# A change to a kernel

A Trainium2 kernel in raw Bass. Each change is traced through the code before it is run; then its result is given, and at the end why.

## The inputs

From the reference program:

~~~python
kernel_name = 'mk_adaln_d1_jaxref_r4_969ac7'
_drawn_inputs = setup_inputs
def setup_inputs(seed: int=0):
    np.random.seed(seed)
    _w = jnp.asarray
    def _L0_attn_setup():
        import jax, jax.numpy as jnp
        import numpy as np
        HIDDEN = 512
        NUM_HEADS = 16
        HEAD_DIM = HIDDEN // NUM_HEADS
        RANK = 64
        BATCH = 1
        SEQ = 512
        key = jax.random.key(seed)
        k1, k2, k3, k4, k5 = jax.random.split(key, 5)
        s_in = 0.02
        return {'hidden_states': jax.random.normal(k1, (BATCH, SEQ, HIDDEN), jnp.float32), 'Wq': jax.random.normal(k2, (RANK, HIDDEN), jnp.float32) * s_in, 'Wk': jax.random.normal(k3, (RANK, HIDDEN), jnp.float32) * s_in, 'Wv': jax.random.normal(k4, (HIDDEN, HIDDEN), jnp.float32) * s_in, 'Wo': jax.random.normal(k5, (HIDDEN, HIDDEN), jnp.float32) * s_in}
    _L0_attn_in = _L0_attn_setup()
    def _L0_ffn_setup():
        import math
        import jax, jax.numpy as jnp
        import numpy as np
        DIM = 512
        RANK = 8
        B, T = (4, 1024)
        def _orthogonal(key, n):
            a = jax.random.normal(key, (n, n), dtype=jnp.float32)
            q, r = jnp.linalg.qr(a)
            q = q * jnp.sign(jnp.diagonal(r))[None, :]
            return q
        key = jax.random.key(seed)
        kx, kf = jax.random.split(key)
        x = jax.random.normal(kx, (B, T, DIM), dtype=jnp.float32)
        fkeys = jax.random.split(kf, RANK)
        factors = jnp.stack([_orthogonal(fkeys[r], DIM) * (r + 1) ** (-0.5) for r in range(RANK)])
        bias = jnp.zeros((DIM,), dtype=jnp.float32)
        return {'x': x, 'factors': factors, 'bias': bias}
    _L0_ffn_in = _L0_ffn_setup()
    _L0_c = _w((lambda *s: np.random.randn(*s).astype(np.float32) * 0.05)(4, 512))
    _L0_wmod = _w((lambda *s: np.random.randn(*s).astype(np.float32) * 0.05)(512, 6 * 512) * 512 ** (-0.5))
    _d = {'L0_attn_hidden_states': _L0_attn_in['hidden_states'], 'L0_attn_Wq': _L0_attn_in['Wq'], 'L0_attn_Wk': _L0_attn_in['Wk'], 'L0_attn_Wv': _L0_attn_in['Wv'], 'L0_attn_Wo': _L0_attn_in['Wo'], 'L0_ffn_factors': _L0_ffn_in['factors'], 'L0_ffn_bias': _L0_ffn_in['bias'], 'L0_c': _L0_c, 'L0_wmod': _L0_wmod}
    _x0 = _d['L0_attn_hidden_states']
    _d['L0_attn_hidden_states'] = jax.random.normal(jax.random.fold_in(jax.random.key(seed), 1), (4, 1024, 512), dtype=_x0.dtype)
    del _x0
    return _d
def setup_inputs(seed=0):
    import zlib
    import numpy as np
    out = dict(_drawn_inputs(seed))
    spreads = {'L0_ffn_bias': (0.0, 0.877)}
    factors = {'L0_attn_Wq': 7.96, 'L0_attn_Wk': 7.449, 'L0_attn_Wv': 7.243, 'L0_attn_Wo': 7.234}
    for name, (base, spread) in spreads.items():
        noise = np.random.default_rng([zlib.crc32(name.encode()), seed]).standard_normal(out[name].shape)
        drawn = base * np.exp(spread * noise) if base else spread * noise
        out[name] = jnp.asarray(drawn.astype(out[name].dtype))
    for name, factor in factors.items():
        out[name] = (out[name] * factor).astype(out[name].dtype)
    return out
~~~

## The kernel

This version passes the check below. Parts that the changes do not touch are left out, as marked.

~~~python
from contextlib import ExitStack
import concourse.bass as bass
from concourse import mybir
F32 = mybir.dt.float32
F32R = mybir.dt.float32r
ACT = mybir.ActivationFunctionType
ALU = mybir.AluOpType
AX_X = mybir.AxisListType.X
P = 128
EPS = 1e-5
GATE_STEPS = 4
GATE_FLOOR = 0.25
SA, CA, GA, SB, CB, GB = range(6)
def adaln_block(nc, x, wqk_t, wv, wo_t, factors, bias, c_t, wmod, out):
    tokens, D = x.shape
    B = c_t.shape[1] // (D // P)
    C = D // P
    TB = tokens // B // P
    T = tokens // P
    PAIRS, PB = T // 2, TB // 2
    KEYS = TB * P
    R = wqk_t.shape[1] // 2
    NF = factors.shape[0]
    HALF = TB // 2
    NS = 3
# ... lines 26 to 29 left out
    gate_rows = nc.dram_tensor("gate_rows", [2, B, D], F32, kind="Internal").ap()
    with ExitStack() as ctx:
        def sb(name, shape, dt=F32, stack=ctx):
            return stack.enter_context(nc.sbuf_tensor(name, shape, dt))
        def bank(name, columns=D):
            return ctx.enter_context(nc.psum_tensor(name, [P, columns], F32))
        def sem(name):
            return ctx.enter_context(nc.semaphore(name))
# ... lines 38 to 56 left out
        bias_bc = sb("bias_bc", [P, D])
        wvo_hi = sb("wvo_hi", [P, C, D], F32R)
        wvo_lo = sb("wvo_lo", [P, C, D], F32R)
        wqk_hi = sb("wqk_hi", [P, C, 2 * R], F32R)
        wqk_lo = sb("wqk_lo", [P, C, 2 * R], F32R)
        xn = sb("xn", [P, D])
# ... lines 63 to 65 left out
        qk_hi = sb("qk_hi", [P, PB, 2 * P], F32R)
        qk_lo = sb("qk_lo", [P, PB, 2 * P], F32R)
        k_both = sb("k_both", [P, 2 * PB, 2 * P], F32R)
# ... lines 69 to 76 stand in the diff
            wmod_1 = sb("wmod_1", [P, C, 2 * D], F32, setup)
            wmod_2 = sb("wmod_2", [P, C, 2 * D], F32, setup)
# ... lines 79 to 84 stand in the diff
        v_hi = sb("v_hi", [P, 2 * TB, D], F32R)
# ... lines 86 to 101 stand in the diff
        ps_v = bank("ps_v")
# ... lines 103 to 118 stand in the diff
        mod_acc = sem("mod_acc")
        rows_done = sem("rows_done")
        mod_tps = sem("mod_tps")
        mod_t_done = sem("mod_t_done")
        wvo_acc, wvo_hi_done, wvo_lo_done = sem("wvo_acc"), sem("wvo_hi_done"), sem("wvo_lo_done")
        wqk_hi_done, wqk_lo_done = sem("wqk_hi_done"), sem("wqk_lo_done")
        f_added, f_hi_done, f_lo_done = sem("f_added"), sem("f_hi_done"), sem("f_lo_done")
        sp_passed, dve_passed, pool_passed = sem("sp_passed"), sem("dve_passed"), sem("pool_passed")
        stats1_done, mv1_done, ve1_done, rstd1_done, nmr1_done = (
            sem(n) for n in ("stats1_done", "mv1_done", "ve1_done", "rstd1_done", "nmr1_done"))
        xn_done, xt_ps, h_f_done, h_hi_done, h_lo_done = (
            sem(n) for n in ("xn_done", "xt_ps", "h_f_done", "h_hi_done", "h_lo_done"))
        v_acc, v_hi_done, v_lo_done = sem("v_acc"), sem("v_hi_done"), sem("v_lo_done")
        qk_acc, qk_hi_done, qk_lo_done, k_hi_done, k_lo_done = (
            sem(n) for n in ("qk_acc", "qk_hi_done", "qk_lo_done", "k_hi_done", "k_lo_done"))
        qs_hi_done, qs_lo_done = sem("qs_hi_done"), sem("qs_lo_done")
        s_acc, max_done, exp_done = sem("s_acc"), sem("max_done"), sem("exp_done")
        pt_ps, pt_hi_done, pt_lo_done, o_acc = (
            sem(n) for n in ("pt_ps", "pt_hi_done", "pt_lo_done", "o_acc"))
        rden_done, attn_done, x1_done = sem("rden_done"), sem("attn_done"), sem("x1_done")
        stats2_done, mv2_done, ve2_done, rstd2_done, nmr2_done = (
            sem(n) for n in ("stats2_done", "mv2_done", "ve2_done", "rstd2_done", "nmr2_done"))
        x2n_done, h2_ps, h2_f_done, h2_hi_done, h2_lo_done = (
            sem(n) for n in ("x2n_done", "h2_ps", "h2_f_done", "h2_hi_done", "h2_lo_done"))
        y_acc, ffn_done, gated_done, y_done = sem("y_acc"), sem("ffn_done"), sem("gated_done"), sem("y_done")
# ... lines 144 to 146 left out
        def wait_alone(eng, passed, semaphore, value):
            eng.wait_ge(semaphore, value)
            eng.sem_inc(passed, 1)
        def batch_of(pair):
            return (pair >> 2) & (B - 1)
# ... lines 152 to 155 left out
        def _(sp):
            def load_x(pair):
                if not isinstance(pair, int) or pair > 0:
                    wait_alone(sp, sp_passed, x_loaded, pair * 16)
                slot = (pair & (2 * PB - 1)) * 2
                sp.dma_start(x_ring[:, bass.ds(slot, 2), :], x_pairs[pair]).then_inc(x_loaded, 16)
            def store_pair(pair):
                wait_alone(sp, sp_passed, y_done, 2 * pair + 2)
                if not isinstance(pair, int) or pair > 0:
# ... lines 165 to 194 stand in the diff
                load_x(pair + 2 * PB)
            turn_over(0)
            with sp.Fori(1, PAIRS - 2 * PB) as pair:
                turn_over(pair)
            with sp.Fori(PAIRS - 2 * PB, PAIRS - 1) as pair:
                store_pair(pair)
            last = PAIRS - 1
            for u in range(2):
                sp.wait_ge(y_done, 2 * last + u + 1)
                sp.dma_start(out_pairs[last][:, u], x_ring[:, 2 * TB - 2 + u, :]).then_inc(last_stored, 16)
            sp.wait_ge(y_stored, last * 16)
            sp.wait_ge(last_stored, 32)
        @block.tensor
        def _(pe):
            def three(acc, a, b, first, last):
                (a_hi, a_lo), (b_hi, b_lo) = a, b
                nc.tensor.matmul(acc, a_hi, b_lo, start=first, stop=False)
                nc.tensor.matmul(acc, a_lo, b_hi, start=False, stop=False)
                return nc.tensor.matmul(acc, a_hi, b_hi, start=False, stop=last)
            def transposes(acc, source, n, base=0):
                for i in range(n):
                    last = nc.tensor.transpose(acc[:, P * i:P * (i + 1)],
# ... lines 217 to 224 stand in the diff
                last.then_inc(mod_acc, 1)
            def modulation_columns(vectors):
# ... lines 227 to 233 stand in the diff
                pe.wait_ge(xn_done, q + 1)
                wait(pe, h_f_done, q)
                transposes(ps_t[1], xn, C).then_inc(xt_ps, 1)
            def project_values(q, u):
                pe.wait_ge(h_lo_done, q + 1)
                wait(pe, v_lo_done, q)
                for k in range(C):
                    h = [part[:, k, P * u:P * (u + 1)] for part in (h_hi, h_lo)]
                    last = three(ps_v[:], h, (wvo_hi[:, k, :], wvo_lo[:, k, :]), k == 0, k == C - 1)
                last.then_inc(v_acc, 1)
            def project_qk(pair):
                wait(pe, qk_lo_done, pair)
                for k in range(C):
                    last = three(ps_qk[:, 0:2 * P], (wqk_hi[:, k, :], wqk_lo[:, k, :]),
                                 (h_hi[:, k, :], h_lo[:, k, :]), k == 0, k == C - 1)
                last.then_inc(qk_acc, 1)
            def scores(t, u, pair):
                pe.wait_ge(qs_hi_done, pair + 1)
                pe.wait_ge(qs_lo_done, pair + 1)
                pe.wait_ge(k_hi_done, (pair >> 2) * PB + PB)
                pe.wait_ge(k_lo_done, (pair >> 2) * PB + PB)
                wait(pe, exp_done, t)
                first = ((pair >> 2) & 1) * PB
                for n in range(2):
                    keys = k_both[:, bass.ds(first + 2 * n, 2), :]
                    acc = ps_s[:, D * n:D * (n + 1)]
                    nc.tensor.matmul(acc, qs_lo[:, P * u:P * (u + 1)], keys, start=True, stop=False)
                    last = nc.tensor.matmul(acc, qs_hi[:, P * u:P * (u + 1)], keys, start=False, stop=True)
                last.then_inc(s_acc, 1)
            def transpose_probs(t, prep):
                pe.wait_ge(exp_done, t + 1)
                wait(pe, h2_f_done, t - 1)
                transposes(ps_t[0], probs, HALF).then_inc(pt_ps, 1)
                if prep:
                    pe.wait_ge(h_f_done, t + TB + 1)
                wait(pe, pt_lo_done, 2 * t)
                transposes(ps_t[1], probs, HALF, HALF).then_inc(pt_ps, 1)
            def transpose_h2(t):
# ... lines 272 to 284 stand in the diff
            def feed_forward(t):
                pe.wait_ge(h2_lo_done, t + 1)
                wait(pe, ffn_done, t)
                for k in range(C):
# ... lines 289 to 349 stand in the diff
            step(PAIRS - PB - 1, 0)
            step(PAIRS - PB - 1, 1, next_x=False)
            with pe.Fori(PAIRS - PB, PAIRS - 1) as g:
                for u in range(2):
# ... lines 354 to 359 stand in the diff
        @block.scalar
        def _(act):
            def rounded(to, source):
                return nc.scalar.activation(to, source, ACT.Identity)
            def modulate(to, source, b, v):
                for k in range(C):
                    last = nc.scalar.activation(to[:, k, :], source[:, P * k:P * (k + 1)], ACT.Identity,
                                                scale=mod_t[:, b, v + 1, k:k + 1], bias=mod_t[:, b, v, k:k + 1])
                return last
            def normalize_x(q, u):
                act.wait_ge(nmr1_done, q + 1)
                wait(act, xt_ps, q)
                nc.scalar.activation(xn[:], x_ring[:, q & (2 * TB - 1), :], ACT.Identity,
                                     scale=rstd1[:, u:u + 1], bias=nmr1[:, u:u + 1]).then_inc(xn_done, 1)
            def modulate_x(q, b):
                act.wait_ge(xt_ps, q + 1)
                wait(act, h_lo_done, q)
                modulate(h_f, ps_t[1], b, 0).then_inc(h_f_done, 1)
            def values(q):
                act.wait_ge(v_acc, q + 1)
                rounded(v_hi[:, q & (2 * TB - 1), :], ps_v[:]).then_inc(v_hi_done, 1)
            def qk(pair):
                act.wait_ge(qk_acc, pair + 1)
                rounded(qk_hi[:, pair & (PB - 1), :], ps_qk[:, 0:2 * P]).then_inc(qk_hi_done, 1)
                rounded(k_both[0:R, pair & (2 * PB - 1), :], ps_qk[R:2 * R, 0:2 * P]).then_inc(k_hi_done, 1)
            def pair_q(pair):
                act.wait_ge(qk_hi_done, pair + 1)
                wait(act, s_acc, 2 * pair)
                source = full(qk_hi[0:R, pair & (PB - 1), :])
                rounded(qs_hi[0:R, :], source)
                rounded(qs_hi[R:2 * R, :], source).then_inc(qs_hi_done, 1)
# ... lines 391 to 394 left out
            def probs_parts(t):
                for half in range(2):
                    act.wait_ge(pt_ps, 2 * t + half + 1)
                    rounded(pt_hi[:, HALF * half:HALF * (half + 1), :],
                            ps_t[half][:]).then_inc(pt_hi_done, 1)
            def normalize_x1(t, u):
                act.wait_ge(nmr2_done, t + 1)
                wait(act, h2_ps, t)
                nc.scalar.activation(x2n[:], x_ring[:, t & (2 * TB - 1), :], ACT.Identity,
                                     scale=rstd2[:, u:u + 1], bias=nmr2[:, u:u + 1]).then_inc(x2n_done, 1)
            def modulate_x1(t, b):
# ... lines 406 to 420 stand in the diff
                    exponentials(t + 1, 1 - u)
                    if u == 0 and not last_pair:
# ... lines 423 to 459 stand in the diff
            step(PAIRS - PB - 1, 0, next_norm=False)
            step(PAIRS - PB - 1, 1, next_x=False, next_norm=False)
            with act.Fori(PAIRS - PB, PAIRS - 1) as g:
                for u in range(2):
# ... lines 464 to 469 stand in the diff
            def rest(to, whole, hi):
                return nc.vector.tensor_tensor(to, whole, full(hi), ALU.subtract)
            def x_stats(q, u):
                nc.vector.bn_stats(stats1[:, u, :], x_ring[:, q & (2 * TB - 1), :]).then_inc(stats1_done, 1)
                wait_alone(dve, dve_passed, stats1_done, q + 1)
                nc.vector.bn_aggr(mv1[:, u, :], stats1[:, u, :]).then_inc(mv1_done, 1)
            def h_parts(q, pair, u):
                dve.wait_ge(h_f_done, q + 1)
                wait(dve, qk_acc, pair)
                here = slice(P * u, P * (u + 1))
                nc.vector.tensor_copy(h_hi[:, :, here], h_f[:]).then_inc(h_hi_done, 1)
                dve.wait_ge(h_hi_done, q + 1)
                rest(h_lo[:, :, here], h_f[:], h_hi[:, :, here]).then_inc(h_lo_done, 1)
            def values(q):
                dve.wait_ge(v_hi_done, q + 1)
                slot = q & (2 * TB - 1)
                rest(v_lo[:, slot, :], ps_v[:], v_hi[:, slot, :]).then_inc(v_lo_done, 1)
            def qk(pair):
                dve.wait_ge(qk_hi_done, pair + 1)
                slot = pair & (PB - 1)
                dve.wait_ge(k_hi_done, pair + 1)
                rest(qk_lo[:, slot, :], ps_qk[:, 0:2 * P], qk_hi[:, slot, :]).then_inc(qk_lo_done, 1)
                dve.wait_ge(qk_lo_done, pair + 1)
                nc.vector.tensor_copy(k_both[R:2 * R, pair & (2 * PB - 1), :],
                                      full(qk_lo[R:2 * R, slot, :])).then_inc(k_lo_done, 1)
            def pair_q(pair):
                dve.wait_ge(qk_lo_done, pair + 1)
                wait(dve, s_acc, 2 * pair)
                source = full(qk_lo[0:R, pair & (PB - 1), :])
# ... lines 499 to 510 left out
            def h2_parts(t):
                dve.wait_ge(h2_f_done, t + 1)
                nc.vector.tensor_copy(h2_hi[:], h2_f[:]).then_inc(h2_hi_done, 1)
                dve.wait_ge(h2_hi_done, t + 1)
                rest(h2_lo[:], h2_f[:], h2_hi[:]).then_inc(h2_lo_done, 1)
            def add_attention(t, u, b):
# ... lines 517 to 520 left out
                nc.vector.scalar_tensor_tensor(out=attn[:], in0=ps_o[:], scalar=rden[:, u:u + 1],
                                               in1=gates[:, 0, b, :], op0=ALU.mult,
                                               op1=ALU.mult).then_inc(attn_done, 1)
                dve.wait_ge(attn_done, t + 1)
                tile = x_ring[:, t & (2 * TB - 1), :]
                nc.vector.tensor_tensor(tile, attn[:], tile, ALU.add).then_inc(x1_done, 1)
                wait_alone(dve, dve_passed, x1_done, t + 1)
                nc.vector.bn_stats(stats2[:, u, :], tile).then_inc(stats2_done, 1)
                wait_alone(dve, dve_passed, stats2_done, t + 1)
                nc.vector.bn_aggr(mv2[:, u, :], stats2[:, u, :]).then_inc(mv2_done, 1)
            def ffn_out(t):
                dve.wait_ge(y_acc, t + 1)
# ... lines 533 to 560 stand in the diff
            dve.wait_ge(silu_steps, 1)
            nc.vector.reciprocal(silu_den[:], silu_den[:]).then_inc(silu_steps, 1)
            dve.wait_ge(silu_steps, 2)
            nc.vector.tensor_tensor(silu_c[:], c_sb[:], silu_den[:], ALU.mult).then_inc(silu_steps, 1)
            dve.wait_ge(x_loaded, 16)
            x_stats(0, 0)
# ... lines 567 to 576 stand in the diff
                dve.wait_ge(rows_done, rows[0] + 2)
                nc.vector.tensor_tensor(gate, acc, sign, ALU.mult).then_inc(rows_done, 1)
                dve.wait_ge(rows_done, rows[0] + 3)
                nc.vector.scalar_tensor_tensor(out=gate, in0=gate, scalar=GATE_FLOOR, in1=sign,
                                               op0=ALU.max, op1=ALU.mult).then_inc(rows_done, 1)
                rows[0] += GATE_STEPS
            def columns(n):
                dve.wait_ge(mod_tps, n + 1)
                for i in range(2):
# ... lines 586 to 630 stand in the diff
            step(PAIRS - PB - 1, 0, next_norm=False)
            step(PAIRS - PB - 1, 1, next_x=False, next_norm=False)
# ... lines 633 to 641 stand in the diff
        def _(pool):
            def inverse_std(count, u, mv, ve, rstd, nmr, mv_done, ve_done, rstd_done, nmr_done):
                wait_alone(pool, pool_passed, mv_done, count)
# ... lines 645 to 648 left out
                wait_alone(pool, pool_passed, rstd_done, count)
                nc.gpsimd.tensor_scalar(nmr[:, one], mv[:, u, 0:1], rstd[:, one], -1.0,
                                        ALU.mult, ALU.mult).then_inc(nmr_done, 1)
            def of_x(q, u):
                inverse_std(q + 1, u, mv1, ve1, rstd1, nmr1, mv1_done, ve1_done, rstd1_done, nmr1_done)
# ... lines 654 to 671 stand in the diff
                                    pattern=[[-1, P]], channel_multiplier=1).then_inc(ident_set, 1)
# ... lines 673 to 705 stand in the diff
           L0_ffn_bias, L0_c, L0_wmod):
    import numpy as np
# ... lines 708 to 712 left out
    laid_out = [
        hidden.reshape(batch * seq, dim),
        np.concatenate([np.asarray(L0_attn_Wq), np.asarray(L0_attn_Wk)]).T,
        np.asarray(L0_attn_Wv),
        np.asarray(L0_attn_Wo).T,
# ... lines 718 to 727 left out
    args.append(nc.dram_tensor("result", (batch * seq, dim), F32, kind="ExternalOutput").ap())
# ... lines 729 to 731 left out
~~~

## The check

Each version is built for the chip and then run in the instruction-level simulator with its race detector on. The run must end, and the outputs must be finite and agree with the reference within bounds. A version can fail by a data race, a semaphore race, a deadlock, NaN or inf, wrong values, a read of memory that it has not written, or a refusal by the build. The simulator fills memory that was never written with NaN and refuses most reads of bytes that still belong to an earlier tile.

## Change 1, to the kernel above

~~~diff
--- before.py
+++ after.py
@@ -69,8 +69,7 @@
         gates = sb("gates", [P, 2, B, D])
         mod_rows = gates[0:B].rearrange("b a c d -> b (a c) d")
         with ExitStack() as setup:
-            sb("under_x", [P, 10, D], F32, setup)
-            f_stage = sb("f_stage", [P, NS, 2, D], F32, setup)
+            sb("under_x", [P, 2 * TB, D], F32, setup)
             sb("under_v_hi", [P, TB, D], F32, setup)
             wmod_0 = sb("wmod_0", [P, C, 2 * D], F32, setup)
             sb("under_v_lo", [P, TB, D], F32, setup)
@@ -79,6 +78,10 @@
             wqk_raw = sb("wqk_raw", [P, C, 2 * R], F32, setup)
             wv_raw = sb("wv_raw", [P, C, D], F32, setup)
             wo_raw = sb("wo_raw", [P, C, D], F32, setup)
+        with ExitStack() as setup:
+            sb("under_stage", [P, 3 * TB + 2, D], F32, setup)
+            f_stage = sb("f_stage", [P, NS, 2, D], F32, setup)
+            sb("under_sum", [P, TB + C, D], F32, setup)
             f_sum = sb("f_sum", [P, C, D], F32, setup)
         wmod_sb = [wmod_0, wmod_1, wmod_2]
         x_ring = sb("x_ring", [P, 2 * TB, D])
@@ -86,16 +89,16 @@
         v_lo = sb("v_lo", [P, 2 * TB, D], F32R)
         pt_hi = sb("pt_hi", [P, TB, P], F32R)
         pt_lo = sb("pt_lo", [P, TB, P], F32R)
+        h2_hi = sb("h2_hi", [P, C, P], F32R)
+        h2_lo = sb("h2_lo", [P, C, P], F32R)
+        x2n = sb("x2n", [P, D])
+        attn = sb("attn", [P, D])
+        ffn = sb("ffn", [P, D])
+        f_hi = sb("f_hi", [P, C, D], F32R)
+        f_lo = sb("f_lo", [P, C, D], F32R)
         probs = sb("probs", [P, KEYS])
         qs_hi = sb("qs_hi", [P, 2 * P], F32R)
         qs_lo = sb("qs_lo", [P, 2 * P], F32R)
-        h2_hi = sb("h2_hi", [P, C, P], F32R)
-        h2_lo = sb("h2_lo", [P, C, P], F32R)
-        f_hi = sb("f_hi", [P, C, D], F32R)
-        f_lo = sb("f_lo", [P, C, D], F32R)
-        x2n = sb("x2n", [P, D])
-        attn = sb("attn", [P, D])
-        ffn = sb("ffn", [P, D])
         h2_f = sb("h2_f", [P, C, P])
         ps_s = bank("ps_s", KEYS)
         ps_t = [bank("ps_t0"), bank("ps_t1")]
@@ -103,16 +106,20 @@
         ps_o = bank("ps_o")
         ps_y = bank("ps_y")
         ps_qk = bank("ps_qk")
-        mod_banks = [ps_s[:, 0:D], ps_s[:, D:], ps_s[:, 0:D], ps_s[:, D:], ps_o[:], ps_y[:]]
+        mod_banks = [ps_s[:, 0:D], ps_s[:, D:], ps_o[:], ps_y[:], ps_o[:], ps_y[:]]
+        row_of = [0, 1, 2, 4, 5, 6]
         wvo_banks = [ps_v, ps_o, ps_y, ps_qk]
-        c_loaded, wqk_loaded, bias_loaded, wv_loaded, wo_loaded, f0_loaded = (
-            sem(n) for n in ("c_loaded", "wqk_loaded", "bias_loaded", "wv_loaded", "wo_loaded", "f0_loaded"))
-        wmod_loaded = [sem(f"wmod_loaded{i}") for i in range(3)]
+        c_loaded, wqk_loaded, bias_loaded, f0_loaded = (
+            sem(n) for n in ("c_loaded", "wqk_loaded", "bias_loaded", "f0_loaded"))
+        wmod_loaded = [[sem(f"wmod_loaded{i}_{k}") for k in range(C)] for i in range(3)]
+        wv_loaded = [sem(f"wv_loaded{k}") for k in range(C)]
+        wo_loaded = [sem(f"wo_loaded{k}") for k in range(C)]
         stage_loaded = [sem(f"stage_loaded{i}") for i in range(NS)]
         x_loaded = sem("x_loaded")
         y_stored = sem("y_stored")
         last_stored = sem("last_stored")
-        gates_stored, gates_loaded = sem("gates_stored"), sem("gates_loaded")
+        gate_stored = [sem("ga_stored"), sem("gb_stored")]
+        gate_loaded = [sem("ga_loaded"), sem("gb_loaded")]
         consts_set = sem("consts_set")
         ident_set = sem("ident_set")
         silu_exp, silu_steps = sem("silu_exp"), sem("silu_steps")
@@ -165,30 +172,46 @@
                     wait_alone(sp, sp_passed, y_stored, pair * 16)
                 slot = (pair & (2 * PB - 1)) * 2
                 sp.dma_start(out_pairs[pair], x_ring[:, bass.ds(slot, 2), :]).then_inc(y_stored, 16)
+            def load_rows(to, source, k, loaded):
+                sp.dma_start(to[:, k, :], source[P * k:P * (k + 1), :]).then_inc(loaded[k], 16)
             def load_wmod(i):
-                sp.dma_start(wmod_sb[i][:], wmod[:, 2 * D * i:2 * D * (i + 1)].rearrange(
-                    "(c p) n -> p c n", p=P)).then_inc(wmod_loaded[i], 16)
+                for k in range(C):
+                    load_rows(wmod_sb[i], wmod[:, 2 * D * i:2 * D * (i + 1)], k, wmod_loaded[i])
+            def spread_gate(i, vector):
+                sp.dma_start(gate_rows[i], mod_rows[:, row_of[vector], :]).then_inc(gate_stored[i], 16)
+                sp.wait_ge(gate_stored[i], 16)
+                sp.dma_start(gates[:, i].rearrange("p b d -> p (b d)"), gate_rows[i].rearrange(
+                    "b d -> (b d)").partition_broadcast(P)).then_inc(gate_loaded[i], 16)
             sp.dma_start(c_sb[:].rearrange("p c b -> p (c b)"), c_t).then_inc(c_loaded, 16)
             load_wmod(0)
             load_x(0)
-            sp.dma_start(wv_raw[:], wv.rearrange("(c p) n -> p c n", p=P)).then_inc(wv_loaded, 16)
-            sp.dma_start(wo_raw[:], wo_t.rearrange("(c p) n -> p c n", p=P)).then_inc(wo_loaded, 16)
             sp.dma_start(wqk_raw[:], wqk_t.rearrange("(c p) n -> p c n", p=P)).then_inc(wqk_loaded, 16)
+            for k in range(C):
+                load_rows(wv_raw, wv, k, wv_loaded)
+                load_rows(wo_raw, wo_t, k, wo_loaded)
+            load_x(1)
             load_wmod(1)
-            load_x(1)
+            load_x(2)
+            load_x(3)
             load_wmod(2)
-            load_x(2)
             sp.dma_start(bias_bc[:], bias.partition_broadcast(P)).then_inc(bias_loaded, 16)
+            load_x(4)
+            load_x(5)
+            sp.wait_ge(mod_acc, SB + 1)
             sp.dma_start(f_sum[:], factors[0].rearrange("(c p) n -> p c n", p=P)).then_inc(f0_loaded, 16)
-            load_x(3)
-            load_x(4)
             for i in range(2 * (NF - 1)):
+                if i == NS:
+                    sp.wait_ge(rows_done, 2 + GATE_STEPS)
+                    sp.wait_ge(mod_tps, 1)
+                    spread_gate(0, GA)
                 wait(sp, f_added, i - NS + 1)
                 src = factors[1 + i // 2].rearrange("(h c p) n -> h p c n", h=2, p=P)[i % 2]
                 sp.dma_start(f_stage[:, i % NS], src).then_inc(stage_loaded[i % NS], 16)
-            sp.wait_ge(f_added, 2 * (NF - 1))
-            for pair in range(5, 2 * PB):
-                load_x(pair)
+            load_x(6)
+            load_x(7)
+            sp.wait_ge(rows_done, 4 + 2 * GATE_STEPS)
+            sp.wait_ge(mod_tps, 2)
+            spread_gate(1, GB)
             def turn_over(pair):
                 store_pair(pair)
                 wait_alone(sp, sp_passed, y_stored, pair * 16 + 16)
@@ -217,8 +240,8 @@
                                                source[:, P * (base + i):P * (base + i + 1)], ident[:])
                 return last
             def modulation(v):
-                pe.wait_ge(wmod_loaded[v // 2], 16)
                 for k in range(C):
+                    pe.wait_ge(wmod_loaded[v // 2][k], 16)
                     last = nc.tensor.matmul(mod_banks[v][0:B, :], silu_c[:, k, :],
                                             wmod_sb[v // 2][:, k, D * (v % 2):D * (v % 2 + 1)],
                                             start=(k == 0), stop=(k == C - 1))
@@ -227,7 +250,7 @@
                 for i, v in enumerate(vectors):
                     for k in range(C):
                         at = (i * C + k) * B
-                        last = nc.tensor.transpose(ps_t[0][:, at:at + B], mod_rows[:, v, P * k:P * (k + 1)],
+                        last = nc.tensor.transpose(ps_t[0][:, at:at + B], mod_rows[:, row_of[v], P * k:P * (k + 1)],
                                                    ident[0:B, 0:B])
                 last.then_inc(mod_tps, 1)
             def transpose_x(q):
@@ -272,13 +295,15 @@
                 pe.wait_ge(x2n_done, t + 1)
                 pe.wait_ge(pt_lo_done, 2 * t + 3)
                 transposes(ps_t[0], x2n, C).then_inc(h2_ps, 1)
-            def attend(t, g):
+            def attend(t, g, between=None):
                 pe.wait_ge(v_lo_done, (g >> 2) * TB + TB)
                 wait(pe, attn_done, t)
                 first = ((g >> 2) & 1) * TB
                 for j in range(TB):
                     if j % HALF == 0:
                         pe.wait_ge(pt_lo_done, 2 * t + 1 + j // HALF)
+                    if j == HALF and between is not None:
+                        transpose_h2(between)
                     v = [part[:, first + j, :] for part in (v_hi, v_lo)]
                     last = three(ps_o[:], (pt_hi[:, j, :], pt_lo[:, j, :]), v, j == 0, j == TB - 1)
                 last.then_inc(o_acc, 1)
@@ -289,61 +314,64 @@
                     last = three(ps_y[:], (h2_hi[:, k, :], h2_lo[:, k, :]),
                                  (f_hi[:, k, :], f_lo[:, k, :]), k == 0, k == C - 1)
                 last.then_inc(y_acc, 1)
-            def step(g, u, prep=True, next_x=True, following=True, before=True):
+            def prep_pair(pair):
+                for u in range(2):
+                    if u:
+                        pe.wait_ge(h_lo_done, 2 * pair + 2)
+                        project_qk(pair)
+                    transpose_x(2 * pair + u + 1)
+                    project_values(2 * pair + u, u)
+            def step(g, u, prep=True, next_x=True, following=True, older=2):
                 t = 2 * g + u
                 transpose_probs(t, prep)
+                if older == 2:
+                    feed_forward(t - 2)
                 if prep:
+                    if u:
+                        pe.wait_ge(h_lo_done, t + TB + 1)
+                        project_qk(g + PB)
                     project_values(t + TB, u)
-                    if u:
-                        project_qk(g + PB)
                 if following:
                     scores(t + 1, 1 - u, g + u)
-                if before:
-                    transpose_h2(t - 1)
                 if next_x:
                     pe.wait_ge(pt_lo_done, 2 * t + 2)
                     transpose_x(t + TB + 1)
-                attend(t, g)
-                if before:
-                    feed_forward(t - 1)
+                attend(t, g, t - 1 if older else None)
             pe.wait_ge(silu_steps, 3)
             modulation(SA)
             modulation(CA)
             pe.wait_ge(ident_set, 2)
+            transpose_x(0)
             pe.wait_ge(rows_done, 2)
             modulation_columns((SA, CA))
-            pe.wait_ge(wv_loaded, 16)
-            pe.wait_ge(wo_loaded, 16)
-            for m in range(C):
-                for k in range(C):
+            for k in range(C):
+                pe.wait_ge(wv_loaded[k], 16)
+                pe.wait_ge(wo_loaded[k], 16)
+                for m in range(C):
                     last = nc.tensor.matmul(wvo_banks[m][:], wv_raw[:, k, P * m:P * (m + 1)], wo_raw[:, k, :],
                                             start=(k == 0), stop=(k == C - 1))
-                last.then_inc(wvo_acc, 1)
+                    if k == C - 1:
+                        last.then_inc(wvo_acc, 1)
+            pe.wait_ge(wqk_lo_done, 1)
+            pe.wait_ge(wvo_lo_done, C)
+            prep_pair(0)
             modulation(GA)
             modulation(SB)
-            pe.wait_ge(wvo_lo_done, C)
+            with pe.Fori(1, PB) as pair:
+                prep_pair(pair)
+            scores(0, 0, 0)
+            pe.wait_ge(rows_done, 3 + GATE_STEPS)
             modulation(CB)
             modulation(GB)
             pe.wait_ge(mod_t_done, 2)
             pe.wait_ge(rows_done, 4 + GATE_STEPS)
             modulation_columns((SB, CB))
+            pe.wait_ge(mod_t_done, 4)
             pe.wait_ge(rows_done, 4 + 2 * GATE_STEPS)
-            pe.wait_ge(wqk_lo_done, 1)
-            transpose_x(0)
-            def prep_pair(pair):
-                for u in range(2):
-                    transpose_x(2 * pair + u + 1)
-                    project_values(2 * pair + u, u)
-                    if u:
-                        project_qk(pair)
-            prep_pair(0)
-            with pe.Fori(1, PB) as pair:
-                prep_pair(pair)
-            scores(0, 0, 0)
-            step(0, 0, before=False)
+            step(0, 0, older=0)
+            step(0, 1, older=1)
             pe.wait_ge(f_hi_done, C)
             pe.wait_ge(f_lo_done, C)
-            step(0, 1)
             with pe.Fori(1, PAIRS - PB - 1) as g:
                 for u in range(2):
                     step(g, u)
@@ -354,6 +382,7 @@
                     step(g, u, prep=False, next_x=False)
             step(PAIRS - 1, 0, prep=False, next_x=False)
             step(PAIRS - 1, 1, prep=False, next_x=False, following=False)
+            feed_forward(T - 2)
             pe.wait_ge(x2n_done, T)
             transposes(ps_t[0], x2n, C).then_inc(h2_ps, 1)
             feed_forward(T - 1)
@@ -406,15 +435,15 @@
                 act.wait_ge(h2_ps, t + 1)
                 wait(act, h2_lo_done, t)
                 modulate(h2_f, ps_t[0], b, 2).then_inc(h2_f_done, 1)
-            def step(g, u, prep=True, next_x=True, next_norm=True, following=True, before=True, last_pair=False):
+            def step(g, u, prep=True, next_x=True, next_norm=True, following=True, older=2, last_pair=False):
                 t = 2 * g + u
                 probs_parts(t)
+                if prep and u:
+                    qk(g + PB)
+                if older:
+                    normalize_x1(t - 1, 1 - u)
                 if prep:
                     values(t + TB)
-                    if u:
-                        qk(g + PB)
-                if before:
-                    modulate_x1(t - 1, batch_of(g - 1 + u))
                 if next_x:
                     modulate_x(t + TB + 1, batch_of(g + u + PB))
                 if following:
@@ -423,37 +452,38 @@
                         pair_q(g + 1)
                 if next_norm:
                     normalize_x(t + TB + 2, u)
-                normalize_x1(t, u)
+                if older:
+                    modulate_x1(t - 1, batch_of(g - 1 + u))
+            def prep_pair(pair):
+                for u in range(2):
+                    q = 2 * pair + u
+                    if u:
+                        qk(pair)
+                    modulate_x(q + 1, batch_of(pair + u))
+                    normalize_x(q + 2, u)
+                    values(q)
             act.wait_ge(c_loaded, 16)
             nc.scalar.activation(silu_den[:], c_sb[:], ACT.Exp, scale=-1.0).then_inc(silu_exp, 1)
+            normalize_x(0, 0)
+            act.wait_ge(wqk_loaded, 16)
+            rounded(wqk_hi[:], wqk_raw[:]).then_inc(wqk_hi_done, 1)
+            act.wait_ge(mod_t_done, 2)
+            modulate_x(0, 0)
+            normalize_x(1, 1)
             for m in range(C):
                 act.wait_ge(wvo_acc, m + 1)
                 rounded(wvo_hi[:, m, :], wvo_banks[m][:]).then_inc(wvo_hi_done, 1)
-            act.wait_ge(wqk_loaded, 16)
-            rounded(wqk_hi[:], wqk_raw[:]).then_inc(wqk_hi_done, 1)
-            normalize_x(0, 0)
-            act.wait_ge(mod_t_done, 2)
-            modulate_x(0, 0)
-            normalize_x(1, 1)
-            def prep_pair(pair):
-                for u in range(2):
-                    q = 2 * pair + u
-                    modulate_x(q + 1, batch_of(pair + u))
-                    normalize_x(q + 2, u)
-                    values(q)
-                    if u:
-                        qk(pair)
             prep_pair(0)
             with act.Fori(1, PB) as pair:
                 prep_pair(pair)
             pair_q(0)
             exponentials(0, 0)
-            act.wait_ge(mod_t_done, 4)
+            step(0, 0, older=0)
             act.wait_ge(f_added, 2 * (NF - 1))
             for k in range(C):
                 rounded(f_hi[:, k, :], f_sum[:, k, :]).then_inc(f_hi_done, 1)
-            step(0, 0, before=False)
-            step(0, 1)
+            act.wait_ge(mod_t_done, 4)
+            step(0, 1, older=1)
             with act.Fori(1, PAIRS - PB - 1) as g:
                 for u in range(2):
                     step(g, u)
@@ -464,6 +494,7 @@
                     step(g, u, prep=False, next_x=False, next_norm=False)
             step(PAIRS - 1, 0, prep=False, next_x=False, next_norm=False, last_pair=True)
             step(PAIRS - 1, 1, prep=False, next_x=False, next_norm=False, following=False)
+            normalize_x1(T - 1, 1)
             modulate_x1(T - 1, B - 1)
         @block.vector
         def _(dve):
@@ -533,28 +564,38 @@
                 wait(dve, y_done, t)
                 nc.vector.scalar_tensor_tensor(out=ffn[:], in0=ps_y[:], scalar=FSCALE, in1=bias_bc[:],
                                                op0=ALU.mult, op1=ALU.add).then_inc(ffn_done, 1)
-            def step(g, u, prep=True, next_x=True, next_norm=True, following=True, before=True, last_pair=False):
+            def step(g, u, prep=True, next_x=True, next_norm=True, following=True, older=2, last_pair=False):
                 t = 2 * g + u
                 probs_rests(t)
+                if older == 2:
+                    ffn_out(t - 2)
                 if prep:
-                    values(t + TB)
                     if u:
                         qk(g + PB)
+                    values(t + TB)
                 if following:
                     row_max(t + 1, 1 - u)
                     if u == 0 and not last_pair:
                         pair_q(g + 1)
-                if before:
-                    h2_parts(t - 1)
-                if next_x:
-                    h_parts(t + TB + 1, g + u + PB, 1 - u)
                 if next_norm:
                     if u == 0:
                         wait_alone(dve, dve_passed, x_loaded, 16 * (g + PB + 2))
                     x_stats(t + TB + 2, u)
+                if next_x:
+                    h_parts(t + TB + 1, g + u + PB, 1 - u)
+                if older:
+                    h2_parts(t - 1)
                 add_attention(t, u, batch_of(g))
-                if before:
-                    ffn_out(t - 1)
+            def prep_pair(pair):
+                for u in range(2):
+                    q = 2 * pair + u
+                    if u:
+                        qk(pair)
+                    if u == 0:
+                        wait_alone(dve, dve_passed, x_loaded, 16 * (pair + 2))
+                    x_stats(q + 2, u)
+                    h_parts(q + 1, pair + u, 1 - u)
+                    values(q)
             nc.vector.memset(minus_half[:], -0.5).then_inc(consts_set, 1)
             dve.wait_ge(silu_exp, 1)
             nc.vector.tensor_scalar(silu_den[:], silu_den[:], 1.0, None, ALU.add).then_inc(silu_steps, 1)
@@ -567,10 +608,12 @@
             x_stats(1, 1)
             rows = [0]
             def row(v):
-                nc.vector.tensor_copy(mod_rows[:, v, :], mod_banks[v][0:B, :]).then_inc(rows_done, 1)
+                dve.wait_ge(mod_acc, v + 1)
+                nc.vector.tensor_copy(mod_rows[:, row_of[v], :], mod_banks[v][0:B, :]).then_inc(rows_done, 1)
                 rows[0] += 1
             def gate_row(v):
-                acc, sign, gate = mod_banks[v][0:B, :], mod_rows[:, GB + 1 + (v == GB), :], mod_rows[:, v, :]
+                dve.wait_ge(mod_acc, v + 1)
+                acc, gate, sign = mod_banks[v][0:B, :], mod_rows[:, row_of[v], :], mod_rows[:, row_of[v] + 1, :]
                 nc.vector.tensor_scalar(sign, acc, 0.0, 2.0, ALU.is_ge, ALU.mult).then_inc(rows_done, 1)
                 dve.wait_ge(rows_done, rows[0] + 1)
                 nc.vector.tensor_scalar(sign, sign, -1.0, None, ALU.add).then_inc(rows_done, 1)
@@ -586,45 +629,32 @@
                     source = ps_t[0][:, i * C * B:(i + 1) * C * B].rearrange("p (c b) -> p b c", b=B)
                     nc.vector.tensor_scalar(mod_t[:, :, 2 * n + i, :], source, float(i), None,
                                             ALU.add).then_inc(mod_t_done, 1)
-            for v in (SA, CA):
-                dve.wait_ge(mod_acc, v + 1)
-                row(v)
+            row(SA)
+            row(CA)
             columns(0)
+            dve.wait_ge(wqk_hi_done, 1)
+            rest(wqk_lo[:], wqk_raw[:], wqk_hi[:]).then_inc(wqk_lo_done, 1)
+            h_parts(0, 0, 0)
             for m in range(C):
                 dve.wait_ge(wvo_hi_done, m + 1)
                 rest(wvo_lo[:, m, :], wvo_banks[m][:], wvo_hi[:, m, :]).then_inc(wvo_lo_done, 1)
-            dve.wait_ge(wqk_hi_done, 1)
-            rest(wqk_lo[:], wqk_raw[:], wqk_hi[:]).then_inc(wqk_lo_done, 1)
-            for v in (GA, SB, CB, GB):
-                dve.wait_ge(mod_acc, v + 1)
-                if v in (GA, GB):
-                    gate_row(v)
-                else:
-                    row(v)
-            columns(1)
-            h_parts(0, 0, 0)
-            def prep_pair(pair):
-                for u in range(2):
-                    q = 2 * pair + u
-                    h_parts(q + 1, pair + u, 1 - u)
-                    if u == 0:
-                        wait_alone(dve, dve_passed, x_loaded, 16 * (pair + 2))
-                    x_stats(q + 2, u)
-                    values(q)
-                    if u:
-                        qk(pair)
             prep_pair(0)
+            gate_row(GA)
+            row(SB)
             with dve.Fori(1, PB) as pair:
                 prep_pair(pair)
             pair_q(0)
             row_max(0, 0)
+            row(CB)
+            columns(1)
+            gate_row(GB)
+            dve.wait_ge(gate_loaded[0], 16)
+            dve.wait_ge(bias_loaded, 16)
+            step(0, 0, older=0)
             for k in range(C):
                 dve.wait_ge(f_hi_done, k + 1)
                 rest(f_lo[:, k, :], f_sum[:, k, :], f_hi[:, k, :]).then_inc(f_lo_done, 1)
-            dve.wait_ge(gates_loaded, 16)
-            dve.wait_ge(bias_loaded, 16)
-            step(0, 0, before=False)
-            step(0, 1)
+            step(0, 1, older=1)
             with dve.Fori(1, PAIRS - PB - 1) as g:
                 for u in range(2):
                     step(g, u)
@@ -633,9 +663,9 @@
             with dve.Fori(PAIRS - PB, PAIRS - 1) as g:
                 for u in range(2):
                     step(g, u, prep=False, next_x=False, next_norm=False)
-            last = PAIRS - 1
-            step(last, 0, prep=False, next_x=False, next_norm=False, last_pair=True)
-            step(last, 1, prep=False, next_x=False, next_norm=False, following=False)
+            step(PAIRS - 1, 0, prep=False, next_x=False, next_norm=False, last_pair=True)
+            step(PAIRS - 1, 1, prep=False, next_x=False, next_norm=False, following=False)
+            ffn_out(T - 2)
             h2_parts(T - 1)
             ffn_out(T - 1)
         @block.gpsimd
@@ -654,18 +684,18 @@
             def of_x1(t, u):
                 inverse_std(t + 1, u, mv2, ve2, rstd2, nmr2, mv2_done, ve2_done, rstd2_done, nmr2_done)
             def result(t, b):
-                pool.wait_ge(ffn_done, t + 1)
+                wait_alone(pool, pool_passed, ffn_done, t + 1)
                 nc.gpsimd.tensor_tensor(ffn[:], ffn[:], gates[:, 1, b, :], ALU.mult).then_inc(gated_done, 1)
-                pool.wait_ge(gated_done, t + 1)
+                wait_alone(pool, pool_passed, gated_done, t + 1)
                 tile = x_ring[:, t & (2 * TB - 1), :]
                 nc.gpsimd.tensor_tensor(tile, ffn[:], tile, ALU.add).then_inc(y_done, 1)
-            def step(g, u, next_norm=True, before=True):
+            def step(g, u, next_norm=True, older=2):
                 t = 2 * g + u
+                if older == 2:
+                    result(t - 2, batch_of(g - 1))
                 if next_norm:
                     of_x(t + TB + 2, u)
                 of_x1(t, u)
-                if before:
-                    result(t - 1, batch_of(g - 1 + u))
             nc.gpsimd.memset(ident[:], 0.0).then_inc(ident_set, 1)
             pool.wait_ge(ident_set, 1)
             nc.gpsimd.affine_select(out=ident[:], in_=ident[:], compare_op=ALU.not_equal, fill=1.0, base=0,
@@ -673,33 +703,28 @@
             pool.wait_ge(consts_set, 1)
             of_x(0, 0)
             of_x(1, 1)
-            pool.wait_ge(f0_loaded, 16)
             def add_factor(i):
+                pool.wait_ge(f0_loaded, 16)
                 pool.wait_ge(stage_loaded[i % NS], 16 * (i // NS + 1))
                 wait(pool, f_added, i - 1)
                 half = f_sum[:, 2 * (i % 2):2 * (i % 2) + 2, :]
                 nc.gpsimd.tensor_tensor(half, half, f_stage[:, i % NS], ALU.add).then_inc(f_added, 1)
+            added = 0
             for q in range(2, TB + 2):
-                if 2 * q - 3 < 2 * (NF - 1):
-                    add_factor(2 * q - 4)
-                    add_factor(2 * q - 3)
                 of_x(q, q % 2)
-            pool.wait_ge(rows_done, 4 + 2 * GATE_STEPS)
-            pool.wait_ge(mod_tps, 2)
-            pool.dma_start(gate_rows[0], mod_rows[:, GA, :]).then_inc(gates_stored, 16)
-            pool.dma_start(gate_rows[1], mod_rows[:, GB, :]).then_inc(gates_stored, 16)
-            pool.wait_ge(gates_stored, 32)
-            pool.dma_start(gates[:].rearrange("p a b d -> p (a b d)"), gate_rows.rearrange(
-                "a b d -> (a b d)").partition_broadcast(P)).then_inc(gates_loaded, 16)
-            pool.wait_ge(gates_loaded, 16)
-            step(0, 0, before=False)
-            step(0, 1)
+                for _ in range((0, 0, 2, 2, 2, 2, 3, 3)[q - 2]):
+                    add_factor(added)
+                    added += 1
+            step(0, 0, older=0)
+            step(0, 1, older=1)
+            pool.wait_ge(gate_loaded[1], 16)
             with pool.Fori(1, PAIRS - PB - 1) as g:
                 for u in range(2):
                     step(g, u)
             with pool.Fori(PAIRS - PB - 1, PAIRS) as g:
                 for u in range(2):
                     step(g, u, next_norm=False)
+            result(T - 2, B - 1)
             result(T - 1, B - 1)
 _NAMES = ["x", "wqk_t", "wv", "wo_t", "factors", "bias", "c_t", "wmod"]
 def kernel(L0_attn_hidden_states, L0_attn_Wq, L0_attn_Wk, L0_attn_Wv, L0_attn_Wo, L0_ffn_factors,
~~~

### Trace

1. The hunks in order, with D=512, C=4, B=4, TB=8, T=32, PAIRS=16, PB=4 and NF=8 (one unit is [P, 512] fp32, 2 KiB).
- Setup memory: `f_stage` and `f_sum` move to a second stack.
- `h2_*`, `x2n`, `attn`, `ffn`, `f_*` move ahead of `probs`, `qs_*`.
- Banks: GA and CB use `ps_o`, SB and GB use `ps_y`; `row_of` is new.
- Semaphores: one per row block for `wmod`, `wv`, `wo`; one pair per gate.
- SP: row loads, new x order, `spread_gate`, factors behind `mod_acc`.
- PE: `transpose_h2` inside `attend`, feed-forward two tiles late, qk before values, prep interleaved with modulation.
- Scalar, Vector, Pool: matching reorders; `gate_row` sign rows; `result` uses `wait_alone`.

2. Layout. Final tensors: `x_ring` 0-16, `v_hi` 16-32, `v_lo` 32-48, `pt_hi` 48-50, `pt_lo` 50-52, `h2_hi` 52, `h2_lo` 53, `x2n` 54, `attn` 55, `ffn` 56, `f_hi` 57-61, `f_lo` 61-65, `probs` 65-67, `qs` 67-68, `h2_f` 68. Setup one: `wmod_0` 24-32, `wmod_1` 40-48, `wmod_2` 48-56, `wqk_raw` 56, `wv_raw` 57-61, `wo_raw` 61-65. Setup two: 26+6 puts `f_stage` at 26-32; 32+12 puts `f_sum` at 44-48. The final total has the same tensors as before and the setup stacks end lower, so space does not grow.

3. Does a factor load hit live weights? `f_stage` covers units 26-32 of `wmod_0` and `f_sum` covers half of `wmod_1`. SP has `sp.wait_ge(mod_acc, SB + 1)`, value 4, reached after SA, CA, GA, SB, the only readers of both. The Trainium skill states on its TensorE page that matmuls complete in program order, so the count is sound.

4. Do early final tensors overwrite setup data? Prep values fill `v_hi` units 16-23 and `v_lo` 32-39, which are padding. `exponentials(0, 0)` and `pair_q(0)` can run before CB and GB read `wmod_2`, but `probs` and `qs` lie at 65-68, outside all setup tensors. `pt_hi` is written after `pt_ps` 1, issued by PE after GB. Value tiles 8 and 9 land at 24, 25 and 40, 41: outside both factor buffers. Tile 10 lands at 26, in scalar `step(1,0)`, after `act.wait_ge(f_added, 2 * (NF - 1))`, 14. `v_lo` tile 12 lands at 44, after Vector's own `f_lo` subtraction, itself behind `f_hi_done`. `f_hi` over `wv_raw` follows `wvo_acc` 4; `f_lo` over `wo_raw` follows `wvo_hi_done`.

5. Modulation banks. `rows_done` runs: SA 1, CA 2, GA 3-6, SB 7, CB 8, GB 9-12. GA and SB enter `ps_o` and `ps_y` after `wvo_lo_done` 4. CB waits for 7, so both banks are read out. `scores(0,0,0)` reuses `ps_s` after PE saw 2. `attend(0)` and the first feed-forward follow `rows_done` 12. The `ps_t[0]` columns follow `mod_t_done` 2, and `transpose_probs(0)` follows 4. The four wvo groups are open together but each has its own bank, so no start clears another's bits.

6. Gate rows. `row_of` gives SA 0, CA 1, GA 2 (sign 3), SB 4, CB 5, GB 6 (sign 7). `spread_gate(0)` overwrites `gates[:, 0]`, rows 0-3; it waits for `rows_done` 6 and `mod_tps` 1, so GA is final and SA, CA are transposed. SB in row 4 may be written meanwhile; its bytes are disjoint. `spread_gate(1)` waits for 12 and `mod_tps` 2. Each DRAM round trip has `sp.wait_ge(gate_stored[i], 16)`. Vector waits for `gate_loaded[0]` before step(0,0); Pool waits for `gate_loaded[1]` before its first `result`.

7. Could the start deadlock? Pool takes `of_x(2)`, `of_x(3)` with no factor, so PE finishes `prep_pair(0)`, then GA and SB; `mod_acc` reaches 4 and SP loads factors. At i=3 SP needs `rows_done` 6, which Vector gives straight after its `prep_pair(0)`. Pool adds 2+2+2+2+3+3 = 14. x pairs 0-5 are issued before the `mod_acc` wait; prep needs at most `x_loaded` 80 and step(0,0) 96. Pair 6 (112, for g=1) follows the factor loop, whose last wait is `f_added` 11. That chain closes. The first transpose needs only `xn_done` 1 and precedes `modulation_columns`, matching scalar's `normalize_x(0, 0)` placed before its `mod_t_done` wait.

8. qk now precedes the odd tile's values. Can `h_parts` overwrite half 1 before `project_values(2p+1, 1)` reads it? `qk_acc` no longer covers that read. Vector's `h_parts(2p+3)` waits for `h_f_done` 2p+4, which needs `xt_ps` 2p+4 from `transpose_x(2p+3)`, issued in the next prep iteration after `project_values(2p+1, 1)`. In steps the same holds: tile t+TB+2 is transposed one step later. Half 0 is read before `project_qk` and guarded by `qk_acc`.

9. `x_stats(q+2)` moved before `h_parts(q+1)`. Are `mv1[u]` and `rstd1[u]` still free? `h_parts(q)` was already passed: q=0 by `h_parts(0, 0, 0)`, t+TB by the previous step. It implies `h_f_done` q+1, hence `normalize_x(q)` and Pool's work on q. The last call, t=21, takes tile 31.

10. Steady state, t=2. PE transposes probs behind `h2_f_done` 1, then `feed_forward(0)` behind `h2_lo_done` 1 from Vector step 1. `ffn_out(0)` waits for `y_acc` 1, then `h2_parts(1)` may overwrite `h2_*`. `transpose_h2(1)` in `attend(2)` waits for `x2n_done` 2, produced early in scalar step 2, and `pt_lo_done` 5, so `ps_t[0]` is free. Scalar's `modulate_x1(1)` ends step 2 and frees it for `h2_f_done` 2. No wait points at a later item of its own chain. `rstd2[u]` is rewritten only after a later `mv2`, which follows `h2_parts`.

11. Middle and end. At g=4, x pair 9 needs pair 1 stored, `y_done` 4: `result(3)` comes in Pool step 5, before Vector step 8. `batch_of(g - 1)` is right for tile t-2. At the end, PE runs feed-forward 30, transpose 31, feed-forward 31; Vector runs `ffn_out(30)`, `h2_parts(31)`, `ffn_out(31)`; Pool gives `result` 30 and 31, so `y_done` reaches 32.

12. New semaphore uses: each row-block and gate semaphore has one DMA, wait value 16, and `stage_loaded` reuse is held by `f_added`. The left-out helper lines are not shown. Pool touches no PSUM.

13. No fault was found. The riskiest new access is Vector overwriting half 1 of `h_hi`/`h_lo` after the swap; `dve.wait_ge(h_f_done, q + 1)` closes it through PE's in-order `transpose_x`. The forecast is that the version passes, with residual risk in the many overlays.

Verdict before the run: it passes the check (chance of passing: 84 in 100).

### Result

The version passed the check.

## Why change 1 passed

A near version deadlocked:

~~~text
DeadlockException: Deadlock detected!
simulate(): machine quiescent with 6 timeline(s) still parked — deadlock:
  Core 0: PL waits for SP, SP waits for PE, PE waits for ACT, ACT waits for PL.
  The program has branches, so an instruction said to be still to come may never run.
  Core 0: PL is stuck at I-3456 (EventSemaphore, just before kernel.py:711): f0_loaded (Sem103) is 0 and must be >= 16. SP I-92 (DMACopy, kernel.py:201) would add 16, but SP is stuck at it.
[cut]
~~~

From that version to this one (the hunks that bear on the fault; 2 others are left out):

~~~diff
--- before.py
+++ after.py
@@ -704,15 +704,16 @@
             of_x(0, 0)
             of_x(1, 1)
-            pool.wait_ge(f0_loaded, 16)
             def add_factor(i):
+                pool.wait_ge(f0_loaded, 16)
                 pool.wait_ge(stage_loaded[i % NS], 16 * (i // NS + 1))
                 wait(pool, f_added, i - 1)
                 half = f_sum[:, 2 * (i % 2):2 * (i % 2) + 2, :]
                 nc.gpsimd.tensor_tensor(half, half, f_stage[:, i % NS], ALU.add).then_inc(f_added, 1)
+            added = 0
             for q in range(2, TB + 2):
-                if 2 * q - 3 < 2 * (NF - 1):
-                    add_factor(2 * q - 4)
-                    add_factor(2 * q - 3)
                 of_x(q, q % 2)
+                for _ in range((0, 0, 2, 2, 2, 2, 3, 3)[q - 2]):
+                    add_factor(added)
+                    added += 1
             step(0, 0, older=0)
             step(0, 1, older=1)
~~~

The ordering most easily broken is Pool's start-up. Factor 0 now sits behind `sp.wait_ge(mod_acc, SB + 1)`, value 4, and PE issues `modulation(GA)` and `modulation(SB)` only after `prep_pair(0)`. That prep runs `transpose_x(2)`, which needs `xn_done` 3. It therefore needs scalar's `normalize_x(2)`, `nmr1_done` 3 and Pool's `of_x(2)`.

The near version had `pool.wait_ge(f0_loaded, 16)` ahead of the whole q loop, so Pool never reached `of_x(2)`. Its message names this circle: PL stuck with `f0_loaded` 0, PL on SP, SP on PE, PE on ACT, ACT on PL. The intermediate semaphores are read from the code, not from the message.

Here the wait stands inside `add_factor`. `of_x(q, q % 2)` comes first, and `(0, 0, 2, 2, 2, 2, 3, 3)[q - 2]` gives no factors for q=2 and q=3. Both tiles' statistics pass, `mod_acc` reaches 4, and factors start after `of_x(4)`. The counts sum to 14 = 2 * (NF - 1).

The deciding rule is from code and message: an in-order engine must not wait for a load whose release needs that engine's own later work. The original kernel had the same early Pool wait, but its SP loaded `f_sum` without waiting for PE.

The diff also moves `probs` and `qs_*` off `wmod_2` (units 48-56). The old placement would likely race with CB and GB.

On a chip. No chip run of this version is shown, and a pass in the simulator leaves that open.

The trace in hindsight. Step 7 decided it: "Pool takes `of_x(2)`, `of_x(3)` with no factor" is exactly the point on which the near version hung, though step 13 named the half-1 overwrite of `h_hi`/`h_lo` as riskiest. Step 4 closed the `probs`/`qs` overlay with units 65-68. Recounted: factors 14, `rows_done` 12, pair 6 at 112, `f_added` 11, last tile 31. The guarded `wait` helper is in left-out lines, so steps 7 and 10 assume its meaning. The pass settles the start-up order and the `h_hi`/`h_lo` half reuse in the simulator only.

To carry over. When a load is newly held behind another engine's progress, follow every engine that waits for that load and check that none of its later work is needed for that progress, here Pool's `of_x` behind `f0_loaded`.
